# A change to a kernel

A Trainium2 kernel in Tile for eight cores. Each change is traced through the code before it is run; then its result is given, and at the end why.

## The inputs

From the reference program:

~~~python
kernel_name = 'mk_seq_preln_d1_jaxref_r8_961147'
_drawn_inputs = setup_float32
def setup_float32(seed: int=0):
    np.random.seed(seed)
    _w = jnp.asarray
    def _L0_attn_setup():
        import jax, jax.numpy as jnp
        import numpy as np
        import math
        B, S, DM = (1, 256, 512)
        H, HKV, HD = (32, 8, 128)
        EPS = 1e-06
        NEG_INF = -1e+30
        def _alibi_slopes(n_heads: int) -> np.ndarray:
            start = 2 ** (-2 ** (-(math.log2(n_heads) - 3)))
            return np.array([start * start ** i for i in range(n_heads)], dtype=np.float32)
        def _rmsnorm(t, w):
            tf = t.astype(jnp.float32)
            inv = jax.lax.rsqrt(jnp.mean(tf * tf, axis=-1, keepdims=True) + EPS)
            return (tf * inv * w).astype(t.dtype)
        key = jax.random.key(0)
        ks = jax.random.split(key, 5)
        std = 0.02
        return {'x': jax.random.normal(ks[0], (B, S, DM), dtype=jnp.float32), 'Wq': jax.random.normal(ks[1], (H * HD, DM), dtype=jnp.float32) * std, 'Wk': jax.random.normal(ks[2], (HKV * HD, DM), dtype=jnp.float32) * std, 'Wv': jax.random.normal(ks[3], (HKV * HD, DM), dtype=jnp.float32) * std, 'Wo': jax.random.normal(ks[4], (H * HD, DM), dtype=jnp.float32).T * (std / math.sqrt(2 * 32)), 'q_norm_w': jnp.ones((HD,), dtype=jnp.float32), 'k_norm_w': jnp.ones((HD,), dtype=jnp.float32)}
    _L0_attn_in = _L0_attn_setup()
    def _L0_ffn_setup():
        import jax, jax.numpy as jnp
        import numpy as np
        ALPHA = 32
        R = 16
        SCALING = ALPHA / R
        key = jax.random.key(0)
        k1, k2, k3, k4 = jax.random.split(key, 4)
        B_, S, D = (4, 256, 512)
        H, r, O = (8, R, 512)
        x = jax.random.normal(k1, (B_, S, D), dtype=jnp.float32)
        A = jax.random.normal(k2, (H, r, D), dtype=jnp.float32) * 0.02
        Bm = jax.random.normal(k3, (H, O, r), dtype=jnp.float32) * 0.02
        Wr = jax.random.normal(k4, (H, D), dtype=jnp.float32) * 0.02
        br = jnp.zeros((H,), dtype=jnp.float32)
        return {'x': x, 'A': A, 'B': Bm, 'Wr': Wr, 'br': br}
    _L0_ffn_in = _L0_ffn_setup()
    _d = {'L0_attn_x': _L0_attn_in['x'], 'L0_attn_Wq': _L0_attn_in['Wq'], 'L0_attn_Wk': _L0_attn_in['Wk'], 'L0_attn_Wv': _L0_attn_in['Wv'], 'L0_attn_Wo': _L0_attn_in['Wo'], 'L0_attn_q_norm_w': _L0_attn_in['q_norm_w'], 'L0_attn_k_norm_w': _L0_attn_in['k_norm_w'], 'L0_ffn_A': _L0_ffn_in['A'], 'L0_ffn_B': _L0_ffn_in['B'], 'L0_ffn_Wr': _L0_ffn_in['Wr'], 'L0_ffn_br': _L0_ffn_in['br']}
    _x0 = _d['L0_attn_x']
    _d['L0_attn_x'] = jax.random.normal(jax.random.fold_in(jax.random.key(0), 1), (2, 1024, 512), dtype=_x0.dtype)
    del _x0
    return _d
def setup_float32(seed=0):
    import zlib
    import numpy as np
    out = dict(_drawn_inputs(seed))
    spreads = {'L0_attn_q_norm_w': (1.0, 0.6), 'L0_attn_k_norm_w': (1.0, 0.6), 'L0_ffn_br': (0.0, 0.1)}
    factors = {'L0_attn_Wq': 3.269, 'L0_attn_Wk': 3.268}
    for name, (base, spread) in spreads.items():
        noise = np.random.default_rng([zlib.crc32(name.encode()), seed]).standard_normal(out[name].shape)
        drawn = base * np.exp(spread * noise) if base else spread * noise
        out[name] = jnp.asarray(drawn.astype(out[name].dtype))
    for name, factor in factors.items():
        out[name] = (out[name] * factor).astype(out[name].dtype)
    return out
def setup_inputs():
    return {k: jnp.asarray(v).astype(jnp.bfloat16) for k, v in setup_float32(0).items()}
~~~

## The kernel

This version passes the check below.

~~~python
import math
import numpy as np
from concourse import mybir
import concourse.bass as bass
from concourse.kernels.custom_comms.mesh import (
    tile_mesh_allgather_device,
    tile_mesh_reducescatter_device,
)
A = mybir.AluOpType
ET = mybir.EngineType
F = mybir.ActivationFunctionType
AX = mybir.AxisListType
BF = mybir.dt.bfloat16
F32 = mybir.dt.float32
GROUPS = [list(range(8))]
ALL = ("core_a", "core_b", "hbm")
B, S, D, HD, NH = 2, 1024, 512, 128, 4
CSHIFT = 8.0
NBINS = 44
PIECES = [(0, 0, 8), (1, 5, 3), (1, 2, 3), (1, 0, 2)]
FFN = [[0], [1], [3, 2]]
ROW = {0: 0, 1: 0, 3: 0, 2: 16 * PIECES[3][2]}
ROWS = [sum(16 * PIECES[k][2] for k in ks) for ks in FFN]
OF = {k: g for g, ks in enumerate(FFN) for k in ks}
UNITS = [(0, [h]) for h in range(NH)]
UNITS += [(1, [0, 1]), (1, [2, 3]), (2, [0, 1]), (2, [2, 3]), (3, [0, 1, 2, 3])]
TH = 13
def input_shard_spec():
    return {
        "L0_attn_Wq": (ALL, None),
        "L0_attn_Wk": (ALL, None),
        "L0_attn_Wv": (ALL, None),
        "L0_attn_Wo": (None, ALL),
    }
def _slopes():
    start = 2 ** (-2 ** (-(math.log2(32) - 3)))
    return np.array([start * start**i for i in range(32)], dtype=np.float32)
def merge(*streams):
    items = []
    for k, (st, lo, hi) in enumerate(streams):
        for i, f in enumerate(st):
            items.append((lo + (hi - lo) * (i + 0.5) / len(st), k, i, f))
    for _, _, _, f in sorted(items, key=lambda t: t[:3]):
        f()
def kernel(tc, ins, outs):
    nc = tc.nc
    x, out = ins["L0_attn_x"], outs[0]
    V, SC, PE, GP = nc.vector, nc.scalar, nc.tensor, nc.gpsimd
    negsl = np.ascontiguousarray(
        np.broadcast_to(-_slopes().reshape(8, 1, NH), (8, 128, NH)).astype(np.float32)
    )
    sl_dram = nc.inline_tensor(negsl, name="neg_slopes")
    id_dram = nc.inline_tensor(np.eye(128, dtype=np.float32), name="ident_f32")
    with (
        tc.sbuf_pool(name="const", bufs=1) as cp,
        tc.sbuf_pool(name="big", bufs=1) as big,
        tc.psum_pool(name="ps", bufs=1) as pp,
        tc.sbuf_pool(name="wk", bufs=2) as wk,
        tc.sbuf_pool(name="fin", bufs=2) as fin,
    ):
        xT = big.tile([128, 4, 2048], BF, name="xT")
        wT = big.tile([128, 4, 768], BF, name="wT")
        wTc = big.tile([128, 4, 768], BF, name="wTc")
        woT = big.tile([128, NH, D], BF, name="woT")
        qkT = [big.tile([128, 5, S], BF, name=f"qkT{b}") for b in range(B)]
        vext = [big.tile([128, 8, 130], BF, name=f"vext{b}") for b in range(B)]
        aT = [big.tile([128, NH, S], BF, name=f"aT{b}") for b in range(B)]
        dec = [big.tile([128, S], BF, name=f"dec{h}") for h in range(NH)]
        def one(shape, dt, name):
            return pp.tile(shape, dt, name=name, tag="one", bufs=4)
        SC.preload_act_table_set("natural_log_exp_and_others")
        xf = x[:, :, :].rearrange("b s d -> (b s) d")
        def load_x(t):
            nc.sync.dma_start_transpose(
                out=xT[:, :, t * 256 : (t + 1) * 256], in_=xf[t * 256 : (t + 1) * 256, :]
            )
        nc.sync.dma_start_transpose(out=wT[:, :, 0:512], in_=ins["L0_attn_Wq"][:, :])
        load_x(0)
        nc.sync.dma_start_transpose(out=wT[:, :, 512:640], in_=ins["L0_attn_Wk"][:, :])
        nc.sync.dma_start_transpose(out=wT[:, :, 640:768], in_=ins["L0_attn_Wv"][:, :])
        for t in range(1, 8):
            load_x(t)
        delta = cp.tile([128, S], F32, name="delta")
        GP.iota(delta[:], pattern=[[1, S]], base=0, channel_multiplier=-1, allow_small_or_imprecise_dtypes=True)
        GP.tensor_scalar_max(out=delta[:, 0:128], in0=delta[:, 0:128], scalar1=0.0)
        pid = nc.gpsimd.partition_id()
        pid_sp = nc.sync.partition_id()
        nsl = cp.tile([128, NH], F32, name="nsl")
        GP.dma_start(out=nsl[:], in_=sl_dram[bass.ds(pid, 1), :, :].rearrange("o p h -> (o p) h"))
        ident_f = cp.tile([128, 128], F32, name="ident_f")
        nsl_e = cp.tile([128, NH], F32, name="nsl_e")
        V.tensor_scalar(out=nsl_e[:], in0=nsl[:], scalar1=128e-6 / math.sqrt(128.0), scalar2=None, op0=A.mult)
        SC.dma_start(out=ident_f[:], in_=id_dram[:, :])
        wqk = cp.tile([128, 2, 128], BF, name="wqk")
        SC.dma_start(out=wqk[:, 0, :], in_=ins["L0_attn_q_norm_w"][:].unsqueeze(0).to_broadcast([128, 128]))
        SC.dma_start(out=wqk[:, 1, :], in_=ins["L0_attn_k_norm_w"][:].unsqueeze(0).to_broadcast([128, 128]))
        ident = cp.tile([128, 128], BF, name="ident")
        V.tensor_copy(ident[:], ident_f[:])
        meanm = cp.tile([128, 128], BF, name="meanm")
        V.memset(meanm[:], 1.0 / 512)
        ones = cp.tile([128, 1], BF, name="ones")
        V.memset(ones[:], 1.0 / 512)
        wq_w = cp.tile([128, 128], BF, name="wq_w")
        V.tensor_tensor(out=wq_w[:], in0=wqk[:, 0, :], in1=wqk[:, 1, :], op=A.mult)
        for b in range(B):
            GP.memset(vext[b][:, :, 128:130], 1.0)
        eps5 = cp.tile([128, 1], F32, name="eps5")
        V.memset(eps5[:], 1e-5)
        cbias = cp.tile([128, 1], F32, name="cbias")
        V.memset(cbias[:], CSHIFT)
        def decay(h):
            SC.activation(dec[h][:], delta[:], F.Exp, bias=cbias[:], scale=nsl[:, h : h + 1])
            GP.affine_select(
                out=dec[h][:, 0:128], in_=dec[h][:, 0:128], pattern=[[1, 128]],
                compare_op=A.is_ge, fill=0.0, base=0, channel_multiplier=-1,
            )
        awT = cp.tile([128, 4, 136], BF, name="awT")
        bT = cp.tile([128, D], BF, name="bT")
        xoT = [cp.tile([128, 4, M], BF, name=f"xoT{g}") for g, M in enumerate(ROWS)]
        vare = cp.tile([128, 16], F32, name="vare")
        rstd = cp.tile([128, 16], F32, name="rstd")
        EXS = math.sqrt(128.0) / 128e-6
        NT = 64 + NBINS + 1
        chk = cp.tile([128, NT], F32, name="chk")
        rls, acc = chk[:, 0:64], chk[:, 64 : 64 + NBINS]
        V.memset(acc, 1.0)
        lim = cp.tile([128, NT], F32, name="lim")
        V.memset(lim[:, 0:64], math.exp(10.0 - CSHIFT))
        V.memset(lim[:, 64 : 64 + NBINS], math.exp(62.0 + CSHIFT))
        V.memset(lim[:, 64 + NBINS : NT], math.exp(13.0))
        ones_f = cp.tile([128, 128], F32, name="ones_f")
        V.memset(ones_f[:], 1.0)
        bin_no = [0]
        def center(lo, hi):
            mp = one([128, 512], F32, "mean_ps")
            for c in range(4):
                PE.matmul(mp[:, 0 : hi - lo], lhsT=meanm[:], rhs=wT[:, c, lo:hi], start=c == 0, stop=c == 3)
            mb = wk.tile([128, 512], BF, name="mb")
            SC.activation(mb[:, 0 : hi - lo], mp[:, 0 : hi - lo], F.Copy)
            for c in range(4):
                V.tensor_tensor(out=wTc[:, c, lo:hi], in0=wT[:, c, lo:hi], in1=mb[:, 0 : hi - lo], op=A.subtract)
        def warm(n):
            wp = one([128, 128], F32, "warm_ps")
            for _ in range(n):
                PE.matmul(wp[:], lhsT=meanm[:], rhs=meanm[:], start=True, stop=True)
        xsq = {}
        def squares(eng, lo, hi, cs=range(4)):
            if lo not in xsq:
                xsq[lo] = wk.tile([128, 4, (hi - lo) * 128], BF, name="xsq", bufs=3)
            c0, c1 = cs[0], cs[-1] + 1
            xg = xT[:, c0:c1, lo * 128 : hi * 128]
            if eng is SC:
                SC.activation(xsq[lo][:, c0:c1, :], xg, F.Square)
            else:
                eng.tensor_tensor(out=xsq[lo][:, c0:c1, :], in0=xg, in1=xg, op=A.mult)
        def stats_mm(lo, hi, st):
            n = hi - lo
            for t in range(n):
                tok = slice((lo + t) * 128, (lo + t + 1) * 128)
                for c in range(4):
                    PE.matmul(st[:, t : t + 1], lhsT=xT[:, c, tok], rhs=ones[:], start=c == 0, stop=c == 3)
                for c in range(4):
                    PE.matmul(
                        st[:, n + t : n + t + 1], lhsT=xsq[lo][:, c, t * 128 : (t + 1) * 128], rhs=ones[:], start=c == 0, stop=c == 3
                    )
        def stats_post(lo, hi, st):
            n = hi - lo
            m2 = wk.tile([128, 4], F32, name="m2")
            SC.activation(m2[:, 0:n], st[:, 0:n], F.Square)
            V.scalar_tensor_tensor(out=vare[:, lo:hi], in0=st[:, n : 2 * n], scalar=1e-5, in1=m2[:, 0:n], op0=A.add, op1=A.subtract)
        def stats_fin(lo, hi):
            n = hi - lo
            lnv = wk.tile([128, 4], F32, name="lnv")
            SC.activation(lnv[:, 0:n], vare[:, lo:hi], F.Ln)
            SC.activation(rstd[:, lo:hi], lnv[:, 0:n], F.Exp, scale=-0.5)
        def qkv_ps(T):
            if T % 2 == 0 and T < TH:
                ps = pp.tile([128, S], F32, name="qkv_ps", tag="sp", bufs=2)
                return ps[:, 0:512], ps[:, 512:768], ps[:, 0:640], ps[:, 768:800]
            return one([128, 512], F32, "pq")[:], one([128, 256], F32, "pk")[:], None, None
        def qkv_mm(T, ps, lo, hi):
            for c in range(4):
                PE.matmul(ps, lhsT=xT[:, c, T * 128 : (T + 1) * 128], rhs=wTc[:, c, lo:hi], start=c == 0, stop=c == 3)
        def qkv(T):
            ps = qkv_ps(T)
            qkv_mm(T, ps[0], 0, 512)
            qkv_mm(T, ps[1], 512, 768)
            return ps
        tiles = {}
        us = {}
        def qkv_evac(T):
            pq, pk, pqk, _ = tiles[T]
            u = us[T] = wk.tile([128, 640], BF, name="u", bufs=5)
            if pqk is not None:
                SC.activation(u[:], pqk, F.Copy)
            else:
                SC.activation(u[:, 0:512], pq, F.Copy)
                SC.activation(u[:, 512:640], pk[:, 0:128], F.Copy)
        def qkv_square(T):
            sq = wk.tile([128, 5, 128], BF, name="sq", bufs=3)
            uh = us[T][:].rearrange("p (h d) -> p h d", h=5)
            GP.tensor_tensor(out=sq[:, 0:2], in0=uh[:, 0:2], in1=uh[:, 0:2], op=A.mult)
            V.tensor_tensor(out=sq[:, 2:5], in0=uh[:, 2:5], in1=uh[:, 2:5], op=A.mult)
            return sq
        def qkv_v(T):
            SC.activation(vext[T // 8][:, T % 8, 0:128], tiles[T][1][:, 128:256], F.Copy, scale=rstd[:, T : T + 1])
        def qkv_sum(sq):
            sh = wk.tile([128, 5, 64], BF, name="sh", bufs=3)
            V.tensor_tensor(out=sh[:], in0=sq[:, :, 0:64], in1=sq[:, :, 64:128], op=A.add)
            ss = wk.tile([128, 5], F32, name="ss", bufs=3)
            V.tensor_reduce(out=ss[:], in_=sh[:], axis=AX.X, op=A.add)
            return ss
        rr = {}
        def qkv_r(T, ss):
            r = wk.tile([128, 5], F32, name="r", bufs=3)
            SC.activation(r[:], ss[:], F.Ln, bias=vare[:, T : T + 1], scale=1.0 / 128e-6)
            SC.activation(r[:], r[:], F.Exp, scale=-0.5)
            rr[T] = r
        def qkv_norm(T):
            b, bt = T // 8, T % 8
            u, r = us[T], rr[T]
            qkn = u
            uq, uk = u[:, 0:512].rearrange("p (h d) -> p h d", h=4), u[:, 512:640]
            GP.tensor_tensor(out=uk, in0=uk, in1=r[:, 4:5].to_broadcast([128, 128]), op=A.mult)
            V.tensor_tensor(out=uq, in0=uq, in1=r[:, 0:4].unsqueeze(2).to_broadcast([128, 4, 128]), op=A.mult)
            GP.tensor_tensor(out=uk, in0=uk, in1=wq_w[:], op=A.mult)
            nc.sync.dma_start_transpose(out=qkT[b][:, :, bt * 128 : (bt + 1) * 128], in_=qkn[:])
        xo = [cp.tile([M, D], BF, name=f"xo{g}") for g, M in enumerate(ROWS)]
        a_nat = cp.tile([128, D], BF, name="a_nat")
        wr_nat = cp.tile([8, D], BF, name="wr_nat")
        b_nat = cp.tile([128, 4, 8, 16], BF, name="b_nat")
        br_t = cp.tile([128, 8], BF, name="br_t")
        def late_loads():
            nc.sync.dma_start_transpose(out=woT[:], in_=ins["L0_attn_Wo"][:, :])
            nc.sync.dma_start(out=a_nat[:], in_=ins["L0_ffn_A"][:, :, :].rearrange("h r d -> (h r) d"))
            nc.sync.dma_start(out=wr_nat[:], in_=ins["L0_ffn_Wr"][:, :])
            for c in range(4):
                nc.sync.dma_start(
                    out=b_nat[:, c],
                    in_=ins["L0_ffn_B"][:, c * 128 : (c + 1) * 128, :].rearrange("h o r -> o h r"),
                )
            nc.sync.dma_start(out=br_t[:], in_=ins["L0_ffn_br"][:].unsqueeze(0).to_broadcast([128, 8]))
            for k, (b, f0, nf) in enumerate(PIECES):
                src = x[b, f0 * 128 : (f0 + nf) * 128, :].rearrange("(f s p) d -> s p f d", s=8, p=16)
                nc.sync.dma_start(
                    out=xo[OF[k]][ROW[k] : ROW[k] + 16 * nf, :], in_=src[bass.ds(pid_sp, 1), :, :, :].rearrange("o p f d -> (o p) f d")
                )
        def ffn_center():
            am = wk.tile([128, 2], F32, name="am", bufs=1)
            V.tensor_reduce(out=am[:, 0:1], in_=a_nat[:], axis=AX.X, op=A.add)
            V.tensor_reduce(out=am[0:8, 1:2], in_=wr_nat[:], axis=AX.X, op=A.add)
            V.tensor_scalar(out=am[:, 0:1], in0=am[:, 0:1], scalar1=1.0 / 512, scalar2=None, op0=A.mult)
            V.tensor_scalar(out=am[0:8, 1:2], in0=am[0:8, 1:2], scalar1=1.0 / 512, scalar2=None, op0=A.mult)
            V.tensor_scalar(out=a_nat[:], in0=a_nat[:], scalar1=am[:, 0:1], scalar2=None, op0=A.subtract)
            V.tensor_scalar(out=wr_nat[:], in0=wr_nat[:], scalar1=am[0:8, 1:2], scalar2=None, op0=A.subtract)
        def ffn_prep():
            tp = one([128, 4, 136], BF, "tp")
            for c in range(4):
                PE.transpose(tp[:, c, 0:128], a_nat[:, c * 128 : (c + 1) * 128], ident[:])
                PE.transpose(tp[:, c, 128:136], wr_nat[:, c * 128 : (c + 1) * 128], ident[0:8, 0:8])
            V.tensor_copy(awT[:], tp[:])
            tp = one([128, 512], BF, "tp")
            for c in range(4):
                PE.transpose(tp[:, c * 128 : (c + 1) * 128], b_nat[:, c].rearrange("p h r -> p (h r)"), ident[:])
            V.tensor_copy(bT[:], tp[:])
            for k, M in enumerate(ROWS):
                tp = one([128, 4, M], BF, "tp")
                for c in range(4):
                    PE.transpose(tp[:, c, :], xo[k][:, c * 128 : (c + 1) * 128], ident[0:M, 0:M])
                V.tensor_copy(xoT[k][:], tp[:])
        def bins_of(units):
            bins = []
            for u in sorted(units, key=lambda u: (-u[2], u[0], u[1])):
                for bn in bins:
                    if sum(v[2] for v in bn) + u[2] <= S:
                        bn.append(u)
                        break
                else:
                    bins.append([u])
            return bins
        def att_scores(k, hs, P):
            b, f0, nf = PIECES[k]
            ilo, ihi = f0 * 128, (f0 + nf) * 128
            units = [(h, jb, ihi - max(ilo, 128 * jb)) for h in hs for jb in range(f0 + nf)]
            def do(gi, bn):
                sp = pp.tile([128, S], F32, name="sp", tag="sp", bufs=2)
                off = 0
                pos = []
                for h, jb, n in bn:
                    pos.append(off)
                    done = 0
                    while done < n:
                        w = min(n - done, 512 - (off + done) % 512)
                        PE.matmul(
                            sp[:, off + done : off + done + w],
                            lhsT=qkT[b][:, 4, jb * 128 : (jb + 1) * 128],
                            rhs=qkT[b][:, h, ihi - n + done : ihi - n + done + w],
                            start=True, stop=True,
                        )
                        done += w
                    off += n
                e = wk.tile([128, S], BF, name="e", bufs=3)
                nb = bin_no[0]
                bin_no[0] += 1
                SC.activation(e[:, 0:off], sp[:, 0:off], F.Exp, scale=EXS, accum_out=acc[:, nb : nb + 1])
                pt = wk.tile([128, S], BF, name=f"pt{gi}")
                for (h, jb, n), o in zip(bn, pos):
                    x0 = ihi - n - 128 * jb
                    (GP if k == 0 and gi == 3 and hs != [0] else V).tensor_tensor(out=pt[:, o : o + n], in0=e[:, o : o + n], in1=dec[h][:, x0 : x0 + n], op=A.mult)
                    P[h, jb] = (pt, o, ihi - n)
            return [lambda gi=gi, bn=bn: do(gi, bn) for gi, bn in enumerate(bins_of(units))]
        def att_values(k, hs, P):
            b, f0, nf = PIECES[k]
            res = []
            on = {}
            def grp(h, u0):
                if u0 == f0:
                    on[h] = wk.tile([128, 8 if b == 0 else 3, 128], BF, name=f"on{b}", bufs=2 if b == 0 else 4)
                ibs = list(range(u0, min(u0 + 3, f0 + nf)))
                pv = one([128, 3, 129], F32, "pv")
                for u, ib in enumerate(ibs):
                    for jb in range(ib + 1):
                        pt, o, i0 = P[h, jb]
                        c0 = o + ib * 128 - i0
                        PE.matmul(pv[:, u, :], lhsT=pt[:, c0 : c0 + 128], rhs=vext[b][:, jb, 0:129], start=jb == 0, stop=jb == ib)
                n = len(ibs)
                rl = rls[:, (b * 4 + h) * 8 + u0 : (b * 4 + h) * 8 + u0 + n]
                V.reciprocal(rl, pv[:, 0:n, 128])
                V.tensor_tensor(
                    out=on[h][:, u0 - f0 : u0 - f0 + n, :], in0=pv[:, 0:n, 0:128],
                    in1=rl.unsqueeze(2).to_broadcast([128, n, 128]), op=A.mult,
                )
            def tr(h):
                if b == 0 and h < 3:
                    nc.sync.dma_start_transpose(
                        out=aT[b][:, h, :].rearrange("p (t q) -> p t q", t=8), in_=on[h][:].rearrange("p t d -> p (t d)")
                    )
                    return
                tp = one([128, S], BF, "tpa")
                for f in range(nf):
                    PE.transpose(tp[:, f * 128 : (f + 1) * 128], on[h][:, f, :], ident[:])
                dst = aT[b][:, h, f0 * 128 : (f0 + nf) * 128]
                if b == 0:
                    V.tensor_copy(dst, tp[:, 0 : nf * 128])
                else:
                    SC.activation(dst, tp[:, 0 : nf * 128], F.Copy)
            for i, h in enumerate(hs):
                for u0 in range(f0, f0 + nf, 3):
                    res.append(lambda h=h, u0=u0: grp(h, u0))
            return res, [lambda h=h: tr(h) for h in hs]
        parts, reds = {}, {}
        part3 = cp.tile([128, PIECES[3][2], D + 2], BF, name="part3")
        V.memset(part3[:, :, D : D + 2], 0.0)
        def proj(k):
            b, f0, nf = PIECES[k]
            def do(f):
                if f == 0:
                    parts[k] = part3 if k == 3 else fin.tile([128, nf, D], BF, name=f"part{min(k, 1)}", bufs=1 + min(k, 1))
                wp = one([128, D], F32, "wp")
                for h in range(NH):
                    PE.matmul(wp[:], lhsT=aT[b][:, h, (f0 + f) * 128 : (f0 + f + 1) * 128], rhs=woT[:, h, :], start=h == 0, stop=h == 3)
                if f % 2 == 0:
                    SC.activation(parts[k][:, f, 0:D], wp[:], F.Copy)
                else:
                    V.tensor_copy(parts[k][:, f, 0:D], wp[:])
            def rs():
                g = OF[k]
                w = D + 2 if g == 2 else D
                if g not in reds:
                    reds[g] = fin.tile([ROWS[g], w], BF, name=f"red{g}", bufs=1)
                dst = reds[g][ROW[k] : ROW[k] + 16 * nf, 0 : D + 2 if k == 3 else D]
                tile_mesh_reducescatter_device(
                    tc, dst, parts[k][:], "R (S p) f n -> S (p f) n", replica_groups=GROUPS, op=A.add
                )
            return [lambda f=f: do(f) for f in range(nf)] + [rs]
        st = {}
        def ffn_a(g):
            M = ROWS[g]
            red = reds[g]
            tp = one([128, 4, M], BF, "tpf")
            for c in range(4):
                PE.transpose(tp[:, c, :], red[:, c * 128 : (c + 1) * 128], ident[0:M, 0:M])
            rT = fin.tile([128, 4, M], BF, name="rT")
            SC.activation(rT[:], tp[:], F.Copy)
            x1 = fin.tile([M, D], F32, name="x1")
            V.tensor_tensor(out=x1[:], in0=red[:, 0:D], in1=xo[g][:], op=A.add)
            bs = fin.tile([M, 6], F32, name="bs")
            V.bn_stats(out=bs[:], in_=x1[:])
            mv = fin.tile([M, 2], F32, name="mv")
            V.bn_aggr(out=mv[:], in_=bs[:])
            rs = fin.tile([M, 1], F32, name="rs")
            SC.activation(rs[:], mv[:, 1:2], F.Ln, bias=eps5[0:M, :])
            SC.activation(rs[:], rs[:], F.Exp, scale=-0.5)
            st[g] = (rT, rs, x1)
        def ffn_b(g):
            M = ROWS[g]
            rT, rs, x1 = st[g]
            lp = one([128, 8 + M], F32, "lp")
            for n_, t_ in enumerate((xoT[g], rT)):
                for c in range(4):
                    PE.matmul(lp[0:M, 0:8], lhsT=t_[:, c, :], rhs=awT[:, c, 128:136], start=n_ + c == 0, stop=n_ == 1 and c == 3)
            for n_, t_ in enumerate((xoT[g], rT)):
                for c in range(4):
                    PE.matmul(lp[:, 8 : 8 + M], lhsT=awT[:, c, 0:128], rhs=t_[:, c, :], start=n_ + c == 0, stop=n_ == 1 and c == 3)
            low = fin.tile([128, M], F32, name="low")
            SC.activation(low[:], lp[:, 8 : 8 + M], F.Copy)
            lg = fin.tile([M, 8], F32, name="lg")
            V.scalar_tensor_tensor(out=lg[:], in0=lp[0:M, 0:8], scalar=rs[:], in1=br_t[0:M, :], op0=A.mult, op1=A.add)
            nm = fin.tile([M, 1], F32, name="nm")
            V.tensor_reduce(out=nm[:], in_=lg[:], axis=AX.X, op=A.max, negate=True)
            es = fin.tile([M, 8, 16], BF, name="es")
            sm = fin.tile([M, 1], F32, name="sme")
            SC.activation(es[:], lg[:].unsqueeze(2).to_broadcast([M, 8, 16]), F.Exp, bias=nm[:], accum_out=sm[:])
            rc = fin.tile([M, 1], F32, name="rc")
            V.reciprocal(rc[:], sm[:])
            V.tensor_scalar(out=rc[:], in0=rc[:], scalar1=rs[:], scalar2=256.0, op0=A.mult, op1=A.mult)
            st[g] = (low, es, rc, x1)
        def ffn_c(g):
            M = ROWS[g]
            low, es, rc, x1 = st[g]
            et = one([128, M], BF, "et")
            PE.transpose(et[:], es[:].rearrange("p h r -> p (h r)"), ident[0:M, 0:M])
            loT = fin.tile([128, M], BF, name="loT")
            V.tensor_tensor(out=loT[:], in0=low[:], in1=et[:], op=A.mult)
            st[g] = (loT, rc, x1)
        def ffn_d(g):
            M = ROWS[g]
            loT, rc, x1 = st[g]
            fp = one([M, D], F32, "fp")
            PE.matmul(fp[:], lhsT=loT[:], rhs=bT[:], start=True, stop=True)
            y = fin.tile([M, D], BF, name="y")
            V.scalar_tensor_tensor(out=y[:], in0=fp[:], scalar=rc[:], in1=x1[:], op0=A.mult, op1=A.add)
            ev = fin.tile([M, 8, D], BF, name="ev")
            tile_mesh_allgather_device(tc, ev[:], y[:], "R P F -> S P R F", replica_groups=GROUPS)
            for k in FFN[g]:
                b, f0, nf = PIECES[k]
                dst = out[b, f0 * 128 : (f0 + nf) * 128, :].rearrange("(f s p) d -> p f s d", s=8, p=16)
                (SC if k == 3 else nc.sync).dma_start(out=dst, in_=ev[ROW[k] : ROW[k] + 16 * nf])
        def guard():
            nt = NT + 64
            ok = wk.tile([128, nt], F32, name="ok", bufs=1)
            V.tensor_tensor(out=ok[:, 0:NT], in0=chk[:], in1=lim[:], op=A.is_le)
            V.tensor_scalar(out=ok[:, NT:nt], in0=rls, scalar1=math.exp(-75.0), scalar2=None, op0=A.is_ge)
            okc = wk.tile([128, 1], F32, name="okc", bufs=1)
            V.tensor_reduce(out=okc[:], in_=ok[:], axis=AX.X, op=A.add)
            cnt = one([128, 1], F32, "okp")
            PE.matmul(cnt[:], lhsT=ones_f[:], rhs=okc[:], start=True, stop=True)
            V.tensor_scalar(
                out=part3[:, 0, D : D + 2], in0=cnt[:].to_broadcast([128, 2]), scalar1=128.0 * nt - 0.5, scalar2=None, op0=A.is_lt
            )
        def read_guard():
            fi = fin.tile([1, 1], mybir.dt.int32, name="fi", bufs=1)
            V.tensor_scalar(out=fi[:], in0=reds[2][0:1, D : D + 1], scalar1=1.0, scalar2=None, op0=A.min)
            return fi
        def slow_tile(b, T, hs=range(NH)):
            n = (T + 1) * 128
            GP.iota(delta[:, 0:n], pattern=[[-1, n]], base=T * 128, channel_multiplier=1, allow_small_or_imprecise_dtypes=True)
            for h in hs:
                sp = pp.tile([128, S], F32, name="sp", tag="sp", bufs=2)
                for lo in range(0, n, 512):
                    hi = min(lo + 512, n)
                    PE.matmul(sp[:, lo:hi], lhsT=qkT[b][:, h, T * 128 : n], rhs=qkT[b][:, 4, lo:hi], start=True, stop=True)
                z = wk.tile([128, S], F32, name="z", tag="xsq", bufs=3)
                V.scalar_tensor_tensor(out=z[:, 0:n], in0=delta[:, 0:n], scalar=nsl_e[:, h : h + 1], in1=sp[:, 0:n], op0=A.mult, op1=A.add)
                GP.affine_select(
                    out=z[:, n - 128 : n], in_=z[:, n - 128 : n], pattern=[[-1, 128]],
                    compare_op=A.is_ge, fill=-1e30, base=0, channel_multiplier=1,
                )
                nm = wk.tile([128, 1], F32, name="nmx")
                V.tensor_reduce(out=nm[:], in_=z[:, 0:n], axis=AX.X, op=A.max, negate=True)
                V.tensor_scalar(out=nm[:], in0=nm[:], scalar1=EXS, scalar2=None, op0=A.mult)
                p = wk.tile([128, S], BF, name="p", tag="e", bufs=3)
                SC.activation(p[:, 0:n], z[:, 0:n], F.Exp, bias=nm[:], scale=EXS)
                tp = one([128, S], BF, "tps")
                for j in range(T + 1):
                    PE.transpose(tp[:, j * 128 : (j + 1) * 128], p[:, j * 128 : (j + 1) * 128], ident[:])
                pT = wk.tile([128, S], BF, name="pT", tag="pt0", bufs=2)
                V.tensor_copy(pT[:, 0:n], tp[:, 0:n])
                pv = one([128, 129], F32, "pvs")
                for j in range(T + 1):
                    PE.matmul(pv[:], lhsT=pT[:, j * 128 : (j + 1) * 128], rhs=vext[b][:, j, 0:129], start=j == 0, stop=j == T)
                on = wk.tile([128, 128], BF, name="ons", tag="on1", bufs=4)
                rl = wk.tile([128, 1], F32, name="rlx")
                V.reciprocal(rl[:], pv[:, 128:129])
                V.tensor_scalar(out=on[:], in0=pv[:, 0:128], scalar1=rl[:], scalar2=None, op0=A.mult)
                tq = one([128, 128], BF, "tqs")
                PE.transpose(tq[:], on[:], ident[:])
                V.tensor_copy(aT[b][:, h, T * 128 : n], tq[:])
        def ffn(k):
            return [lambda f=f: f(k) for f in (ffn_a, ffn_b, ffn_c, ffn_d)]
        with tc.manual_schedule(engines={ET.PE, ET.Activation, ET.DVE, ET.Pool, ET.SP}):
            warm(34)
            center(0, 512)
            warm(8)
            tiles[0], tiles[1] = qkv_ps(0), qkv_ps(1)
            squares(V, 0, 2)
            decay(0)
            qkv_mm(0, tiles[0][0], 0, 512)
            decay(1)
            center(512, 768)
            decay(2)
            qkv_mm(1, tiles[1][0], 0, 512)
            stats_mm(0, 2, tiles[0][3])
            qkv_mm(0, tiles[0][1], 512, 768)
            stats_post(0, 2, tiles[0][3])
            stats_fin(0, 2)
            qkv_mm(1, tiles[1][1], 512, 768)
            squares(V, 2, 4)
            sqs, sss = {}, {}
            GROUP = {2: (2, 4), 4: (4, 8), 8: (8, 12), 12: (12, 16)}
            def step(T):
                if 2 <= T < 16:
                    tiles[T] = qkv_ps(T)
                    if T in GROUP:
                        stats_mm(*GROUP[T], tiles[T][3])
                    qkv_mm(T, tiles[T][0], 0, 512)
                    qkv_mm(T, tiles[T][1], 512, 768)
                if 2 <= T:
                    qkv_r(T - 2, sss[T - 2])
                    qkv_norm(T - 2)
                if T in GROUP:
                    stats_post(*GROUP[T], tiles[T][3])
                if T < 16:
                    qkv_evac(T)
                if 1 <= T < 17:
                    sss[T - 1] = qkv_sum(sqs[T - 1])
                    qkv_v(T - 1)
                if T in GROUP:
                    stats_fin(*GROUP[T])
                if T < 16:
                    sqs[T] = qkv_square(T)
                if T == 1:
                    squares(V, 4, 8)
                if T in (4, 5, 6, 7):
                    squares(GP, 12, 16, [T - 4])
                if T in (4, 5):
                    squares(V, 8, 12, range(T * 2 - 8, T * 2 - 6))
                if T == 7:
                    decay(3)
                if T == 6:
                    junk = wk.tile([128, 4, 128], BF, name="junk", tag="mb", bufs=2)
                    SC.activation(junk[:], wTc[:, :, 640:768], F.Square, accum_out=chk[:, 64 + NBINS : NT])
            for T in range(TH):
                step(T)
            Ps = [{} for _ in UNITS]
            bins = att_scores(UNITS[0][0], UNITS[0][1], Ps[0])
            for T in range(TH, 16):
                step(T)
                if bins:
                    bins.pop(0)()
            for f in bins:
                f()
            step(16)
            step(17)
            late_loads()
        with tc.manual_schedule(engines={ET.PE}):
            units = UNITS
            fills = {
                2: [ffn_center],
                3: [ffn_prep],
                4: proj(0),
                6: proj(1) + ffn(0)[0:1],
                7: ffn(0)[1:4],
                8: proj(2) + ffn(1)[0:2],
            }
            left = []
            for n, (k, hs) in enumerate(units):
                vals, trs = att_values(k, hs, Ps[n])
                nxt = att_scores(units[n + 1][0], units[n + 1][1], Ps[n + 1]) if n + 1 < len(units) else []
                merge((vals, 0, 1), (nxt, 0, 1), (left, 0.12, 0.2), (fills.get(n, []), 0.25, 1))
                left = trs
            for f in left:
                f()
            p3 = proj(3)
            for f in p3[:-1] + [guard, p3[-1]]:
                f()
            for f in ffn(1)[2:4]:
                f()
            fa, fb, fc, fd = ffn(2)
            fa()
            fi = read_guard()
            for f in (fb, fc, fd):
                f()
            assert bin_no[0] <= NBINS
            unsafe = nc.values_load(fi[0:1, 0:1], min_val=0, max_val=1)
            with tc.If(unsafe != 0, preferred_fallthrough_block=False):
                for b in range(B):
                    for T in range(8):
                        slow_tile(b, T)
                V.memset(part3[:, :, D : D + 2], 0.0)
                reds.clear()
                for g, ks in enumerate(FFN):
                    for f in sum([proj(k) for k in ks], []) + ffn(g):
                        f()
~~~

## The check

Each version is built for the chip and then run in the instruction-level simulator with its race detector on. The run must end, and the outputs must be finite and agree with the reference within bounds. A version can fail by a data race, a semaphore race, a deadlock, NaN or inf, wrong values, a read of memory that it has not written, or a refusal by the build. The simulator fills memory that was never written with NaN and refuses most reads of bytes that still belong to an earlier tile. Tile gives a tile its slot at its first write; tiles of one tag take their slots in the order in which the code first writes them, while other ready work may be reordered; a deadlock over slots is found when the kernel is built. The race detector takes semaphore waits and drains, with what follows from them, as order. Queue order serves between TensorE's matmuls and transposes, except in the row-tile case below; on another engine it does not order a compute instruction's write after an earlier compute instruction's read, whatever the distance. It also counts as data races, when nothing orders them, two engines on one PSUM bank and 32-partition quadrant, reads included; two matmuls from different row tiles of one tiling mode into one bank and quadrant; and two Pool instructions in which different Q7 cores both read or both write the same 16 partitions, the cores being counted from each operand's start partition. A wait on an engine's compute instruction covers its earlier compute instructions. Most reads of SBUF or PSUM bytes last written under another tensor's name are refused, padding included.

## Change 1, to the kernel above

~~~diff
--- before.py
+++ after.py
@@ -253,21 +253,23 @@
             V.tensor_scalar(out=am[0:8, 1:2], in0=am[0:8, 1:2], scalar1=1.0 / 512, scalar2=None, op0=A.mult)
             V.tensor_scalar(out=a_nat[:], in0=a_nat[:], scalar1=am[:, 0:1], scalar2=None, op0=A.subtract)
             V.tensor_scalar(out=wr_nat[:], in0=wr_nat[:], scalar1=am[0:8, 1:2], scalar2=None, op0=A.subtract)
-        def ffn_prep():
+        def prep_a():
             tp = one([128, 4, 136], BF, "tp")
             for c in range(4):
                 PE.transpose(tp[:, c, 0:128], a_nat[:, c * 128 : (c + 1) * 128], ident[:])
                 PE.transpose(tp[:, c, 128:136], wr_nat[:, c * 128 : (c + 1) * 128], ident[0:8, 0:8])
             V.tensor_copy(awT[:], tp[:])
+        def prep_b():
             tp = one([128, 512], BF, "tp")
             for c in range(4):
                 PE.transpose(tp[:, c * 128 : (c + 1) * 128], b_nat[:, c].rearrange("p h r -> p (h r)"), ident[:])
             V.tensor_copy(bT[:], tp[:])
-            for k, M in enumerate(ROWS):
-                tp = one([128, 4, M], BF, "tp")
-                for c in range(4):
-                    PE.transpose(tp[:, c, :], xo[k][:, c * 128 : (c + 1) * 128], ident[0:M, 0:M])
-                V.tensor_copy(xoT[k][:], tp[:])
+        def prep_x(k):
+            M = ROWS[k]
+            tp = one([128, 4, M], BF, "tp")
+            for c in range(4):
+                PE.transpose(tp[:, c, :], xo[k][:, c * 128 : (c + 1) * 128], ident[0:M, 0:M])
+            V.tensor_copy(xoT[k][:], tp[:])
         def bins_of(units):
             bins = []
             for u in sorted(units, key=lambda u: (-u[2], u[0], u[1])):
@@ -436,17 +438,32 @@
                 b, f0, nf = PIECES[k]
                 dst = out[b, f0 * 128 : (f0 + nf) * 128, :].rearrange("(f s p) d -> p f s d", s=8, p=16)
                 (SC if k == 3 else nc.sync).dma_start(out=dst, in_=ev[ROW[k] : ROW[k] + 16 * nf])
-        def guard():
-            nt = NT + 64
-            ok = wk.tile([128, nt], F32, name="ok", bufs=1)
+        okp = []
+        def guard_most():
+            ok = wk.tile([128, NT + 64], F32, name="ok", bufs=1)
             V.tensor_tensor(out=ok[:, 0:NT], in0=chk[:], in1=lim[:], op=A.is_le)
-            V.tensor_scalar(out=ok[:, NT:nt], in0=rls, scalar1=math.exp(-75.0), scalar2=None, op0=A.is_ge)
-            okc = wk.tile([128, 1], F32, name="okc", bufs=1)
+            V.tensor_scalar(out=ok[:, NT:], in0=rls, scalar1=math.exp(-75.0), scalar2=None, op0=A.is_ge)
+            for o in (0, NT):
+                V.memset(last_piece(ok[:, o : o + 64]), 0.0)
+            okc = wk.tile([128, 1], F32, name="okc")
             V.tensor_reduce(out=okc[:], in_=ok[:], axis=AX.X, op=A.add)
+            okp.append(okc)
+        def last_piece(t):
+            return t.rearrange("p (b h u) -> p b h u", b=2, h=4)[:, 1, :, 0 : PIECES[3][2]]
+        def guard_last():
+            n = 4 * PIECES[3][2]
+            ok = wk.tile([128, 2, 4, n // 4], F32, name="okl", bufs=1)
+            V.tensor_scalar(out=ok[:, 0], in0=last_piece(rls), scalar1=math.exp(10.0 - CSHIFT), scalar2=None, op0=A.is_le)
+            V.tensor_scalar(out=ok[:, 1], in0=last_piece(rls), scalar1=math.exp(-75.0), scalar2=None, op0=A.is_ge)
+            okc = wk.tile([128, 1], F32, name="okc")
+            V.tensor_reduce(out=okc[:], in_=ok[:].rearrange("p a h u -> p (a h u)"), axis=AX.X, op=A.add)
+            okp.append(okc)
             cnt = one([128, 1], F32, "okp")
-            PE.matmul(cnt[:], lhsT=ones_f[:], rhs=okc[:], start=True, stop=True)
+            for i, t in enumerate(okp):
+                PE.matmul(cnt[:], lhsT=ones_f[:], rhs=t[:], start=i == 0, stop=i == 1)
             V.tensor_scalar(
-                out=part3[:, 0, D : D + 2], in0=cnt[:].to_broadcast([128, 2]), scalar1=128.0 * nt - 0.5, scalar2=None, op0=A.is_lt
+                out=part3[:, 0, D : D + 2], in0=cnt[:].to_broadcast([128, 2]),
+                scalar1=128.0 * (NT + 64) - 0.5, scalar2=None, op0=A.is_lt,
             )
         def read_guard():
             fi = fin.tile([1, 1], mybir.dt.int32, name="fi", bufs=1)
@@ -524,17 +541,20 @@
                     qkv_evac(T)
                 if 1 <= T < 17:
                     sss[T - 1] = qkv_sum(sqs[T - 1])
-                    qkv_v(T - 1)
+                    if T <= TH:
+                        qkv_v(T - 1)
                 if T in GROUP:
                     stats_fin(*GROUP[T])
+                if TH <= T < 16:
+                    qkv_v(T)
                 if T < 16:
                     sqs[T] = qkv_square(T)
                 if T == 1:
                     squares(V, 4, 8)
                 if T in (4, 5, 6, 7):
                     squares(GP, 12, 16, [T - 4])
-                if T in (4, 5):
-                    squares(V, 8, 12, range(T * 2 - 8, T * 2 - 6))
+                if T in (3, 4):
+                    squares(V, 8, 12, range(T * 2 - 6, T * 2 - 4))
                 if T == 7:
                     decay(3)
                 if T == 6:
@@ -555,26 +575,26 @@
             late_loads()
         with tc.manual_schedule(engines={ET.PE}):
             units = UNITS
+            a0, b0, c0, d0 = ffn(0)
+            a1, b1, c1, d1 = ffn(1)
             fills = {
-                2: [ffn_center],
-                3: [ffn_prep],
-                4: proj(0),
-                6: proj(1) + ffn(0)[0:1],
-                7: ffn(0)[1:4],
-                8: proj(2) + ffn(1)[0:2],
+                2: [([ffn_center], 0.25, 1)],
+                3: [([prep_a, prep_b] + [lambda k=k: prep_x(k) for k in range(3)], 0.3, 1)],
+                4: [(proj(0), 0.25, 0.75)],
+                6: [(proj(1), 0.25, 0.9), ([a0], 0.15, 0.25), ([b0], 0.6, 0.7)],
+                7: [([c0], 0, 0.1), ([d0], 0.4, 0.6)],
+                8: [(proj(2), 0.25, 0.8), ([a1], 0.2, 0.3), ([b1], 0.7, 0.8), ([guard_most], 0.6, 0.7)],
             }
             left = []
             for n, (k, hs) in enumerate(units):
                 vals, trs = att_values(k, hs, Ps[n])
                 nxt = att_scores(units[n + 1][0], units[n + 1][1], Ps[n + 1]) if n + 1 < len(units) else []
-                merge((vals, 0, 1), (nxt, 0, 1), (left, 0.12, 0.2), (fills.get(n, []), 0.25, 1))
+                merge((vals, 0, 1), (nxt, 0, 1), (left, 0.12, 0.2), *fills.get(n, []))
                 left = trs
             for f in left:
                 f()
             p3 = proj(3)
-            for f in p3[:-1] + [guard, p3[-1]]:
-                f()
-            for f in ffn(1)[2:4]:
+            for f in [guard_last] + p3 + [c1, d1]:
                 f()
             fa, fb, fc, fd = ffn(2)
             fa()
~~~

### Trace

1. The hunks in order.
- `ffn_prep` becomes `prep_a`, `prep_b`, `prep_x(k)`. The tiles are the same (`tp` of tag "one", `awT`, `bT`, `xoT`).
- `guard` becomes `guard_most` and `guard_last`. It touches `chk`, `lim`, `ok` [128,173], a new `okl` [128,2,4,2], `okc` with two slots instead of one, and PSUM `okp` as a two-matmul group.
- `qkv_v` for T = 13..15 moves one step earlier. `squares(V, 8, 12, ...)` moves to steps 3 and 4.
- `fills` holds streams with their own ranges. `guard_most` goes into unit 8 and `guard_last` goes before `proj(3)`.

2. Prep split. The bodies are unchanged, and `lambda k=k: prep_x(k)` binds 0, 1, 2, the three entries of `ROWS` (128, 48, 80). Each `tp` is written and evacuated within one function, so no "one" slot is held across an interleaved item. `a_nat`, `wr_nat`, `b_nat` and `xo` come from `late_loads`, and `ffn_center` ran in unit 2. Closed.

3. `qkv_v` coverage. `if T <= TH` inside `1 <= T < 17` gives tiles 0..12 at steps 1..13, and `TH <= T < 16` gives 13, 14, 15. Every tile is written once.
Does `qkv_v(13)` have its scale? `rstd[:, 12:16]` is written by `stats_fin(12, 16)` at step 12, so yes.
Tile 13's `pk` comes from `one([128, 256], F32, "pk")`, with its matmuls earlier in the same step. `qkv_evac(13)` releases `pq`, and `qkv_v(13)` releases `pk` after `qkv_evac` reads it. Slots are freed earlier than before, so no new wait arises.

4. Squares. `T * 2 - 6` to `T * 2 - 4` gives chunks 0,1 at T=3 and 2,3 at T=4, so all four are written before `stats_mm(8, 12)` at step 8.
Slots of `xsq` (three) are taken in the order lo = 0, 2, 4, 8, 12. At T=3, lo=8 takes the slot of lo=0, last read by `stats_mm(0, 2)` before step 0. At T=4, lo=12 takes the slot of lo=2, read at step 2. No cycle.

5. Fill positions, unit 4. `left` holds head 3's transpose at 0.16, and `proj(0)` starts after 0.25, so `aT[0]` is complete.
Unit 6: `a0` at 0.2 reads `reds[0]`, created by `rs` in unit 4. `proj(1)` has four items at about 0.33, 0.49, 0.66, 0.82, and the transposes of unit 5 stand at 0.14 and 0.18. `b0` at 0.65 follows `a0`.
Unit 7: `c0` at 0.05 and `d0` at 0.5.
Unit 8: `left` at 0.14 and 0.18, `a1` at 0.25 (its `reds[1]` came in unit 6), `proj(2)` from 0.32, `guard_most` at 0.65, `b1` at 0.75.
The collective order remains rs0, rs1, ag0, rs2, rs3, ag1, ag2. `fin` tiles rotate by two, and group 0's `x1` is finished by `d0` before `fa` of group 2. Closed.

6. Guard arithmetic. `NT` = 64+44+1 = 109 and `ok` has 173 columns. `last_piece` picks b=1, h=0..3, u=0..1, eight columns in each 64-column block. `guard_most` zeroes 16 of 173, leaving at most 157 ones per partition, and `guard_last` adds 2·4·2 = 16. The sum is 173 = `NT + 64`, which matches `128.0 * (NT + 64) - 0.5`.
The two matmuls use `start=i == 0, stop=i == 1` on one column, a proper group. `okc` has two slots and two live tiles. Shapes [128,4,2] agree on both sides, all in SBUF on the Vector engine. Closed.

7. Who has written `chk[:]` when `guard_most` reads it? The accumulator columns are set by `V.memset(acc, 1.0)`, and the last scores were emitted in unit 7 as `nxt`. Column 108 comes from `junk` at step 6. Columns 0:64, `rls`, have no memset; they are written only by `V.reciprocal(rl, pv[:, 0:n, 128])`.
Unit 8 is `(3, [0, 1, 2, 3])` with f0=0, nf=2, so there is one group per head: four items at 0.125, 0.375, 0.625, 0.875. `guard_most` stands at 0.65, hence after heads 0, 1, 2 and before head 3. Head 3 writes columns (1·4+3)·8 = 56 and 57.

8. Can reordering hide this? Only PE is held to code order, but Tile orders the later reciprocal on columns 56:58 after the guard's read of `chk[:]`, a write after a read of the same bytes. So on every schedule `in0=chk[:]` and `in0=rls` take in two columns that nothing has written. `chk` has its own `bufs=1` slot in `cp`, so no earlier tile supplies data, and the bytes hold the simulator's NaN fill.

9. Does the memset cure it? `V.memset(last_piece(ok[:, o : o + 64]), 0.0)` overwrites the results, including columns 56, 57 and 165, 166 of `ok`. A comparison presumably yields a finite 0 or 1 from NaN, and that result is discarded, so the sum and the output flag are right. It cleans the result, not the read: the two compare instructions have already consumed never-written bytes, and the check names such a read as a failure. In the code before the change, `guard` stood after all four heads and read only written columns. Whether a NaN operand whose result is discarded is tolerated is the one uncertainty.

10. `guard_last` reads `last_piece(rls)` after every unit 8 value group, so all eight columns exist. It writes only `part3[:, 0, D : D + 2]`, which does not overlap `proj(3)`'s `0:D`, and rs3 follows both. Closed.

11. Space. With 32-byte padding: `big` 81,984; `const` about 20,000; `wk` about 65,700 (six `pt` names at two slots of 2048, `xsq` 12,288, `u` 6,400, `e` 6,144, `ok` 704, the rest); `fin` about 44,540 (`ev` 16,384, `part` 14,336, the rest). The total is about 212,220 against roughly 208 KiB, or 212,992. The growth is about 96 bytes (`okl` 64, a second `okc` 32). It fits by this count; allocations inside the collective helpers are not printed.

12. Weighing. Slots, PE order, collectives and the guard count hold. The one fault found is certain on every schedule: `guard_most` reads `rls` columns 56 and 57 before head 3 writes them. The finite result and the later memset leave some chance of a pass, but the read itself is of unwritten memory and is the forecast failure.

Verdict before the run: it reads memory that it has not written, or goes out of bounds (chance of passing: 32 in 100).

### Result

The version read memory that it had not written, or went out of bounds.

~~~text
concourse.bass_interp.WorkerFailure: Worker process crashed during simulation: 1 (exit code 1), 2 (exit code 1), 3 (exit code 1), 4 (exit code 1), 5 (exit code 1), 6 (exit code 1), 7 (exit code 1), 8 (exit code 1)
Worker 1 raised RuntimeError: Attempt to read data for sbuf tensor chk_172 (id: 38) accessed memory that's partially uninitialized
(The other workers' errors are in this exception's `raised`, and on stderr.)
~~~

## Trying a fix

Step 7 found this fault: the message's `chk_172` is `chk`, partially uninitialized because `guard_most` reads columns 56 and 57 before head 3. Those bytes need a defined value first. Presetting only `last_piece(rls)` keeps the early guard and leaves every other column under the check.

~~~diff
--- before.py
+++ after.py
@@ -451,4 +451,5 @@
         def last_piece(t):
             return t.rearrange("p (b h u) -> p b h u", b=2, h=4)[:, 1, :, 0 : PIECES[3][2]]
+        V.memset(last_piece(rls), 1.0)
         def guard_last():
             n = 4 * PIECES[3][2]
~~~

The memset is emitted before both scheduled blocks, so it precedes all reciprocals and both compares. Head 3 later overwrites columns 56 and 57, and `guard_last` reads the real values, so the count stays 173. No space is added. The remaining risks are a race between the early compare and the later reciprocal, or a fault after the guard that the crash hid; Tile should order the former. Chance of passing: 86 in 100.

The patched version passed the check.

The run confirms that the read of unwritten bytes is gone and that no second fault shows; it was not run on a chip. The memset changes no result, since what both compares in `guard_most` give on the eight columns is still discarded. So the patch only quiets the check, and the guard stays where the change put it. "Leaves every other column under the check" is too wide: `V.memset(acc, 1.0)` already presets 64 to 107. Compares that skip these columns would need no memset.

## Why change 1 failed

The check counts a compare's read of bytes that nothing has written as a failure, whatever becomes of the result. The failing version zeroes the compares' results afterwards, so `ok` is clean but the read is not. Before the change, `guard` stood after all four heads of unit 8, so every column of `rls` had its reciprocal.

On a chip the stale words would only feed compares whose results are overwritten, so by the code the output would not change: the checker objects. Not run there.

The trace in hindsight. Steps 7 and 8 decided it: the position 0.65 against 0.875, and two columns with no memset. The message settles the doubt of step 9, whether an operand whose result is discarded is tolerated: it is not.

Steps 6 and 10 hold by the printed code, but the passing run does not prove them. A short count would only set the flag and send the kernel down the slow path, which recomputes the output. The preset would also hide a `guard_last` that read a column before its head had written it. Step 11's total leaves out the unprinted helpers, and step 9's "presumably" rests on a guess about NaN compares, which the runs do not test.

To carry over. When a check over a whole buffer is moved ahead of the last producer of some columns, list who writes each column before the new position; masking the results afterwards does not make the read legal.
